# A change to a kernel

A Trainium2 kernel in raw Bass. Each change is traced through the code before it is run; then its result is given, and at the end why.

## The reference

~~~python
import numpy as np
import jax
import jax.numpy as jnp
def _softmax(x, axis=-1):
    return jax.nn.softmax(x, axis=axis)
def _gelu(x):
    return jax.nn.gelu(x, approximate=True)
def _silu(x):
    return jax.nn.silu(x)
def _sigmoid(x):
    return jax.nn.sigmoid(x)
def _layernorm(x, axis=-1, eps=1e-05):
    m = jnp.mean(x, axis=axis, keepdims=True)
    v = jnp.var(x, axis=axis, keepdims=True)
    return (x - m) / jnp.sqrt(v + eps)
def _scatter_add(tgt, idx, src, axis=0):
    return tgt.at[idx].add(src)
def _segment_sum(src, seg, n):
    return jax.ops.segment_sum(src, seg, n)
kernel_name = 'mk_adj_preln_d1_adj_r2_eeea70'
def setup_inputs(seed: int=0):
    np.random.seed(seed)
    _w = jnp.asarray
    def _rec_inputs():
        import jax
        import jax.numpy as jnp
        _gk = jax.random.key(seed)
        x = -0.0005207 + 1.001 * jax.random.normal(jax.random.fold_in(_gk, 1), (4096, 128), jnp.float32)
        _a = jax.random.bernoulli(jax.random.fold_in(_gk, 2), 0.00195312, (4096, 4096))
        adj = _a.astype(jnp.int32)
        return (x, adj)
    x, adj = _rec_inputs()
    def _L0_gnn_setup():
        import jax, jax.numpy as jnp
        import numpy as np
        ALPHA = 0.2
        MASK_VAL = -9000000000000000.0
        key = jax.random.key(seed)
        k1, k2, k3, k4 = jax.random.split(key, 4)
        N, Fin, Fout = (4096, 128, 128)
        h = jax.random.normal(k1, (N, Fin), dtype=jnp.float32)
        adj = jax.random.randint(k2, (N, N), 0, 2, dtype=jnp.int32)
        W = jax.random.normal(k3, (Fin, Fout), dtype=jnp.float32) * 0.06
        a = jax.random.normal(k4, (2 * Fout, 1), dtype=jnp.float32) * 0.06
        return {'h': h, 'adj': adj, 'W': W, 'a': a}
    _L0_gnn_all = _L0_gnn_setup()
    _L0_gnn_in = {k: v for k, v in _L0_gnn_all.items() if k in ('W', 'a')}
    del _L0_gnn_all
    return {'x': x, 'adj': adj, 'L0_gnn_W': _L0_gnn_in['W'], 'L0_gnn_a': _L0_gnn_in['a']}
def reference(x, adj, L0_gnn_W, L0_gnn_a):
    import jax
    import jax.numpy as jnp
    def _L0_gnn_ref(h, adj, W, a):
        import jax, jax.numpy as jnp
        import numpy as np
        ALPHA = 0.2
        MASK_VAL = -9000000000000000.0
        Fout = W.shape[1]
        Wh = h @ W
        a1, a2 = (a[:Fout, 0], a[Fout:, 0])
        e = (Wh @ a1)[:, None] + (Wh @ a2)[None, :]
        e = jnp.where(e > 0, e, ALPHA * e)
        e = jnp.where(adj > 0, e, MASK_VAL)
        attention = jax.nn.softmax(e, axis=1)
        h_prime = attention @ Wh
        return jax.nn.elu(h_prime)
    h = jnp.maximum(_layernorm(x, axis=-1), 0.0)
    x = x + _L0_gnn_ref(h, adj, L0_gnn_W, L0_gnn_a)
    return x
_drawn_inputs = setup_inputs
def setup_inputs(seed=0):
    import zlib
    import numpy as np
    out = dict(_drawn_inputs(seed))
    spreads = {}
    factors = {}
    for name, (base, spread) in spreads.items():
        noise = np.random.default_rng([zlib.crc32(name.encode()), seed]).standard_normal(out[name].shape)
        drawn = base * np.exp(spread * noise) if base else spread * noise
        out[name] = jnp.asarray(drawn.astype(out[name].dtype))
    for name, factor in factors.items():
        out[name] = (out[name] * factor).astype(out[name].dtype)
    return out
~~~

## The kernel

This version passes the check below. Parts that the changes do not touch are left out, as marked.

~~~python
from contextlib import ExitStack
import math
import concourse.bass as bass
from concourse import mybir
ALU = mybir.AluOpType
ACT = mybir.ActivationFunctionType
AX = mybir.AxisListType
F32 = mybir.dt.float32
F16 = mybir.dt.float16
BF16 = mybir.dt.bfloat16
I32 = mybir.dt.int32
U32 = mybir.dt.uint32
U8 = mybir.dt.uint8
P = 128
BT = 4
BLOCK = BT * P
CT = 2 * BT
CHUNK = CT * P
EPS = 1e-5
ALPHA = 0.2
B = 1.0 - ALPHA
LOG_WEIGHT = 7.5 * math.log(2.0)
LOG_VALUE = 10.0 * math.log(2.0)
SEED = 2.0 ** -50
WEIGHT_RANGE = (0.6, 60000.0)
VALUE_SQUARES = 60000.0 ** 2
VALUE_RMS = 4.0
MASKED = 9e15
RING = 4
WORDS = 4
PT = 3
def bass_graph_attention(nc: bass.Bass, x: bass.AP, adj: bass.AP, w: bass.AP, a: bass.AP, out: bass.AP):
    N, F = x.shape
    T = N // P
    NB = N // BLOCK
    G = NB // 2
    C = N // CHUNK
    U = NB
    V = F + 1
    W2 = F + 2
    VP = 160
    LO, HI = 0, 1
    BANKS = ((0, 3), (3, 6), (6, 8))
# ... lines 44 to 49 left out
    with ExitStack() as ctx:
        def sb(name, shape, dt):
            return ctx.enter_context(nc.sbuf_tensor(name, shape, dt))
        def ps(name, shape, dt):
            return ctx.enter_context(nc.psum_tensor(name, shape, dt))
        def sem(name):
            return ctx.enter_context(nc.semaphore(name))
        x_sb = sb("x_sb", [P, T, F], F32)
        raw = sb("raw", [P, RING, CT, BLOCK], I32)
        mask = sb("mask", [P, RING, CT, BLOCK], U8)
        words = sb("words", [P, WORDS, CHUNK], F32)
        g_row = sb("g_row", [P, N], F32)
        val = sb("val", [P, T, 2, VP], F16)
        wh_sb = sb("wh_sb", [P, T, W2], F32)
        h_t = sb("h_t", [P, 4, BLOCK], F32)
        hn = sb("hn", [P, 2, BT, F], F32)
        v32 = sb("v32", [P, 2, CT, F], F32)
# ... lines 67 to 89 left out
        dv = sb("dv", [P, T], F32)
        seed_row = sb("seed_row", [P, V], F32)
# ... lines 92 to 108 left out
        acc = ps("acc", [P, 4, 512], F32)
        mask_t = ps("mask_t", [P, 2, 2, 512], F32)
        aux = acc[:, 3, :]
# ... lines 112 to 116 left out
        def acc_tile(t):
            return acc[:, t // PT, (t % PT) * V:(t % PT + 1) * V]
        def acc_bank(k):
            t0, t1 = BANKS[k]
            return acc[:, k, 0:(t1 - t0) * V].rearrange("p (t v) -> p t v", v=V)
        def projected(bank, n):
            return bank[:, 0:n * W2].rearrange("p (t f) -> p t f", f=W2)
        def group(g):
            return slice(g * CT, (g + 1) * CT)
        def turned_bank(b):
            return mask_t[:, 1, b % 2, :]
        x_in = [sem(f"x_in{b}") for b in range(NB)]
        w_in = sem("w_in")
        raw_in = [[sem(f"raw_in{s}_{k}") for k in range(2)] for s in range(RING)]
        first_bytes = sem("first_bytes")
        act_bytes = sem("act_bytes")
# ... lines 133 to 138 left out
        consts = sem("consts")
# ... lines 140 to 145 left out
        hn_act = sem("hn_act")
# ... lines 147 to 152 left out
        ht_ready = sem("ht_ready")
        wh_ps = sem("wh_ps")
        wh_ready = sem("wh_ready")
        exps_ready = sem("exps_ready")
        word_ready = sem("word_ready")
        v32_first = sem("v32_first")
        v32_ready = sem("v32_ready")
        vh_ready = sem("vh_ready")
        vl_first = sem("vl_first")
        vl_ready = sem("vl_ready")
        z_ready = sem("z_ready")
        spread_ps = sem("spread_ps")
        grow_ready = sem("grow_ready")
        wh_sum = sem("wh_sum")
        mean_ps = sem("mean_ps")
        mean_ready = sem("mean_ready")
# ... lines 169 to 202 left out
        GEN_STEPS = 10
        OUT_DMAS = C - 1 + 4
        block = ctx.enter_context(nc.Block())
        def wait_bank(engine, c, k):
            if k < 2:
                engine.wait_ge(acc_done, 2 * c + k + 1)
            else:
                engine.wait_ge(words_free, U * BT * (c + 1))
        @block.sync
        def _(sp):
            def load_x(b):
                sp.dma_start(x_sb[:, b * BT:(b + 1) * BT, :], x_v[b]).then_inc(x_in[b], 16)
            def load_raw(n, k):
                sp.dma_start(raw[:, n % RING, k * BT:(k + 1) * BT], adj_v[n // U, k, n % U]).then_inc(raw_in[n % RING][k], 16)
            for b in range(4):
                load_x(b)
            load_raw(0, 0)
            for b in range(4, 6):
                load_x(b)
            load_raw(0, 1)
            for b in range(6, NB):
                load_x(b)
            for n in range(1, C * U):
                for k in range(2):
                    if n == RING and k == 0:
                        sp.wait_ge(first_bytes, 1)
                    elif n >= RING:
                        sp.wait_ge(act_bytes, 2 * (n - RING) + k)
                    load_raw(n, k)
            last = x_sb[:, (C - 1) * CT:C * CT]
            sp.wait_ge(last_res, 1)
            sp.dma_start(out_v[C - 1, :, 0, 0:3], last[:, 0:3]).then_inc(out_done, 16)
            sp.wait_ge(last_res, 2)
            sp.dma_start(out_v[C - 1, :, 0, 3:4], last[:, 3:4]).then_inc(out_done, 16)
            sp.dma_start(out_v[C - 1, :, 1, 0:2], last[:, 4:6]).then_inc(out_done, 16)
            sp.wait_ge(last_res, 3)
            sp.dma_start(out_v[C - 1, :, 1, 2:4], last[:, 6:8]).then_inc(out_done, 16)
            sp.wait_ge(general_ready, 1)
            with sp.If(sp.value_load(general[0:1, 0:1], min_val=0, max_val=1) > 0):
                sp.wait_ge(out_done, 16 * OUT_DMAS)
                with sp.Fori(0, NB) as b:
                    with sp.Fori(0, BT) as q:
                        sp.wait_ge(gen_res, b * BT + q + 1)
                        sp.nop(nofuse=True)
                        sp.dma_start(adj_rows, adj_rows_v[bass.ds(b, 1), :, bass.ds(q, 1)].rearrange("g p q j -> (g p q) j")
# ... lines 248 to 258 left out
        def _(pool):
            nc.gpsimd.memset(ident[:], 0.0).then_inc(ident_ready, 1)
            pool.wait_ge(ident_ready, 1)
            nc.gpsimd.affine_select(out=ident[:], in_=ident[:], compare_op=ALU.not_equal, fill=1.0, base=0,
                                    pattern=[[-1, P]], channel_multiplier=1).then_inc(ident_ready, 1)
            pool.wait_ge(ident_ready, 2)
            nc.gpsimd.tensor_copy(ident_b[:], ident[:]).then_inc(ident_ready, 1)
            nc.gpsimd.memset(ones[:], 1.0)
            nc.gpsimd.memset(seed_row[:], SEED).then_inc(consts, 1)
            pool.sem_inc(hp_ready, 1)
            def inverse_deviation(i, t0, t1):
                pool.wait_ge(var_ready, i + 1)
                nc.gpsimd.tensor_tensor(half_rstd[:, t0:t1], var4[:, t0:t1], minus_half[:, 0:t1 - t0], ALU.pow).then_inc(rstd_ready, 1)
            def centre(b):
                pool.wait_ge(mean_in, b // 2 + 2)
                pool.wait_ge(ht_ps, b - 1)
                for q in range(2, BT):
                    t = b * BT + q
                    last = nc.gpsimd.tensor_scalar(hn[:, b % 2, q], x_sb[:, t], -2.0, twice[:, t:t + 1], ALU.mult, ALU.add)
                last.then_inc(hn_pool, 1)
            def weigh(g):
                pool.wait_ge(z_ready, 2)
                if g == 2:
                    pool.wait_ge(vl_first, 2)
                if g == 3:
                    pool.wait_ge(vl_ready, 1)
                nc.gpsimd.tensor_tensor(v32[:, g % 2], wh_sb[:, group(g), 0:F],
                                        dv[:, group(g)].unsqueeze(2).broadcast_to([P, CT, F]), ALU.mult).then_inc(v32_ready, 1)
                pool.wait_ge(vh_ready, g + 2)
                nc.gpsimd.tensor_tensor(val[:, group(g), 1, 0:F], v32[:, g % 2], val[:, group(g), 0, 0:F], ALU.subtract
                                        ).then_inc(vl_ready, 1)
            inverse_deviation(0, 0, BT)
            inverse_deviation(1, BT, CT)
            for g in range(1, G):
                centre(2 * g)
                centre(2 * g + 1)
                inverse_deviation(g + 1, g * CT, (g + 1) * CT)
            for g in range(1, G):
                weigh(g)
            pool.wait_ge(vl_ready, G - 1)
            total = v32[:, 0]
            nc.gpsimd.tensor_tensor(total, wh_sb[:, group(0), 0:F], wh_sb[:, group(1), 0:F], ALU.add).then_inc(wh_sum, 1)
            for g in range(2, G):
                pool.wait_ge(wh_sum, g - 1)
                nc.gpsimd.tensor_tensor(total, total, wh_sb[:, group(g), 0:F], ALU.add).then_inc(wh_sum, 1)
            for i, n in enumerate((4, 2, 1)):
                pool.wait_ge(wh_sum, G - 1 + i)
                nc.gpsimd.tensor_tensor(total[:, 0:n], total[:, 0:n], total[:, n:2 * n], ALU.add).then_inc(wh_sum, 1)
            def tail(c):
                pool.wait_ge(rz_ready, c + 1)
                nc.gpsimd.tensor_tensor(hp[:], num[:, :, 0:F], rz[:].unsqueeze(2).broadcast_to([P, CT, F]), ALU.mult
                                        ).then_inc(hp_ready, 1)
                pool.wait_ge(hp_ready, c + 2)
                pool.nop(nofuse=True)
                nc.gpsimd.tensor_scalar(neg[:], hp[:], 0.0, None, ALU.min).then_inc(neg_ready, 1)
                pool.wait_ge(pos_ready, c + 1)
                nc.gpsimd.tensor_tensor(hp[:], hp[:], x_sb[:, group(c)], ALU.add).then_inc(sum_ready, 1)
                pool.wait_ge(res_ready, c + 1)
            pool.wait_ge(squares_ready, G)
# ... lines 318 to 333 left out
        def _(act):
# ... lines 335 to 338 left out
            def centre(b):
                act.wait_ge(mean_in, b + 1 if b < 2 else b // 2 + 2)
                if b >= 2:
                    act.wait_ge(ht_ps, b - 1)
                for q in range(2) if b >= 2 else range(2, BT):
                    t = b * BT + q
                    last = nc.scalar.activation(hn[:, b % 2, q], x_sb[:, t], ACT.Identity, scale=-2.0, bias=twice[:, t:t + 1])
                last.then_inc(hn_act, 1)
            def rectify(b):
                act.wait_ge(ht_ps, b + 1)
                if b >= 4:
                    act.wait_ge(wh_ps, 3 * (b // 2 - 2) + 3)
                nc.scalar.activation(h_t[:, b % 4], turned_bank(b), ACT.Relu, scale=-1.0).then_inc(ht_ready, 1)
            def exponentials(g0, g1):
                act.wait_ge(wh_ready, 3 * g1)
                tt = slice(g0 * CT, g1 * CT)
                f1, f2 = (wh_sb[:, tt, F + u] for u in range(2))
                for row, f, scale, bias in ((gq[:, 0, tt], f1, -B, log_weight), (gq[:, 1, tt], f2, B, log_weight),
                                            (dv[:, tt], f2, ALPHA, log_value)):
                    nc.scalar.activation(row, f, ACT.Exp, scale=scale, bias=bias[:, 0:1]).then_inc(exps_ready, 1)
            def high_values(g, t0, t1):
                if g == 0:
                    act.wait_ge(v32_first, t1 // BT)
                else:
                    act.wait_ge(v32_ready, g)
                nc.scalar.copy(val[:, g * CT + t0:g * CT + t1, 0, 0:F], v32[:, g % 2, t0:t1]).then_inc(vh_ready, 1)
            def to_bytes(c, u, k):
                n = c * U + u
                act.wait_ge(raw_in[u % RING][k], (2 * c + u // RING + 1) * 16)
                if n >= RING:
                    act.wait_ge(turned, n - RING + 1)
                nc.scalar.activation(mask[:, u % RING, k * BT:(k + 1) * BT], raw[:, u % RING, k * BT:(k + 1) * BT], ACT.Sigmoid,
                                     scale=64.0, bias=step_bias[:, 0:1]).then_inc(act_bytes, 1)
            def row_copy(g, k):
                act.wait_ge(spread_ps, 2 * g + k + 1)
                nc.scalar.copy(g_row[:, g * CHUNK + k * 512:g * CHUNK + (k + 1) * 512], mask_t[:, 0, k, :] if g == 0 else aux
                               ).then_inc(grow_ready, 1)
            def square(g):
                if g >= 1:
                    act.wait_ge(squares_ready, g)
                nc.scalar.activation(neg[:], val[:, group(g), 0, 0:F], ACT.Square, accum_out=squares[:, g:g + 1]
                                     ).then_inc(squares_ready, 1)
            centre(0)
            centre(1)
            act.wait_ge(wt_ps, 1)
            nc.scalar.copy(wa_t[:], aux[:, 0:W2]).then_inc(wt_ready, 1)
            rectify(0)
            act.wait_ge(wa_ps, 1)
            nc.scalar.copy(w_sb[:, F:W2], aux[:, F:W2]).then_inc(wa_ready, 1)
            rectify(1)
            centre(2)
# ... lines 390 to 392 left out
            rectify(3)
            row_copy(0, 0)
            row_copy(0, 1)
            high_values(0, 0, BT)
            to_bytes(0, 0, 1)
            centre(4)
            centre(5)
            rectify(4)
            rectify(5)
            high_values(0, BT, CT)
            centre(6)
            centre(7)
            to_bytes(0, 1, 0)
            rectify(6)
            rectify(7)
            to_bytes(0, 1, 1)
            exponentials(1, G)
            to_bytes(0, 2, 0)
            to_bytes(0, 2, 1)
            high_values(1, 0, CT)
            to_bytes(0, 3, 0)
            high_values(2, 0, CT)
            to_bytes(0, 3, 1)
            high_values(3, 0, CT)
            for i in range(2 * (G - 1)):
                row_copy(1 + i // 2, i % 2)
                to_bytes(0, 4 + i // 2, i % 2)
            to_bytes(0, 7, 0)
            to_bytes(0, 7, 1)
            act.wait_ge(vh_ready, 2 + G - 1)
            for g in range(G):
                square(g)
            def tail(c):
                act.wait_ge(neg_ready, c + 1)
                nc.scalar.activation(hp[:], hp[:], ACT.Relu).then_inc(pos_ready, 1)
                nc.scalar.activation(neg[:], neg[:], ACT.Exp).then_inc(ex_ready, 1)
            def store(c):
                act.wait_ge(res_ready, c + 1)
                act.dma_start(out_v[c].rearrange("p b q f -> p b (q f)"),
                              x_sb[:, group(c)].rearrange("p (b q) f -> p b (q f)", b=2)).then_inc(out_done, 16)
            for c in range(1, C):
                for u in range(6):
                    for k in range(2):
                        to_bytes(c, u, k)
                tail(c - 1)
# ... lines 438 to 465 left out
        def _(dve):
            links = [0]
            def link(ins):
                links[0] += 1
                ins.then_inc(dve_chain, 1)
                dve.wait_ge(dve_chain, links[0])
# ... lines 472 to 476 left out
            def row_halves(b):
                dve.wait_ge(x_in[b], 16)
                for t in range(b * BT, (b + 1) * BT):
                    last = nc.vector.bn_stats(stats[:, t, :], x_sb[:, t, :])
                return last
            def moments(i, t0, t1):
                tt = slice(t0, t1)
                nc.vector.tensor_tensor(twice[:, tt], stats[:, tt, 1], stats[:, tt, 4], ALU.add).then_inc(mean_in, 1)
                link(nc.vector.tensor_tensor(apart[:, tt], stats[:, tt, 1], stats[:, tt, 4], ALU.subtract))
                nc.vector.scalar_tensor_tensor(spread_sq[:, tt], stats[:, tt, 2], F * EPS, stats[:, tt, 5], ALU.add, ALU.add)
                link(nc.vector.tensor_tensor(apart[:, tt], apart[:, tt], apart[:, tt], ALU.mult))
                nc.vector.scalar_tensor_tensor(var4[:, tt], spread_sq[:, tt], 4.0 / F, apart[:, tt], ALU.mult, ALU.add
                                               ).then_inc(var_ready, 1)
            def centre(b):
                dve.wait_ge(mean_in, b + 1)
                for q in range(2):
                    t = b * BT + q
                    last = nc.vector.tensor_scalar(hn[:, b % 2, q], x_sb[:, t], -2.0, twice[:, t:t + 1], ALU.mult, ALU.add)
                last.then_inc(hn_dve, 1)
            def keep_projected(g, k):
                t0, t1 = BANKS[k]
                tt = slice(g * CT + t0, g * CT + t1)
                dve.wait_ge(wh_ps, 3 * g + k + 1)
                dve.wait_ge(rstd_ready, g + 2 if g else 1 + (t1 > BT))
                nc.vector.tensor_tensor(wh_sb[:, tt], projected(acc[:, k, :], t1 - t0),
                                        half_rstd[:, tt].unsqueeze(2).broadcast_to([P, t1 - t0, W2]), ALU.mult).then_inc(wh_ready, 1)
            def make_words(g0, g1, exps):
                tt = slice(g0 * CT, g1 * CT)
                dve.wait_ge(exps_ready, exps - 1)
                link(nc.vector.tensor_scalar(gq_hi[:, :, tt].bitcast(U32), gq[:, :, tt].bitcast(U32), 0xFFFFE000, None,
                                             ALU.bitwise_and))
                nc.vector.tensor_copy(gq_word_h[:, :, tt, HI], gq_hi[:, :, tt]).then_inc(word_ready, 1)
                nc.vector.tensor_tensor(gq_word_h[:, :, tt, LO], gq[:, :, tt], gq_hi[:, :, tt], ALU.subtract).then_inc(word_ready, 1)
            def split_weights_sums(g0, g1, exps):
                tt = slice(g0 * CT, g1 * CT)
                dve.wait_ge(exps_ready, exps)
                link(nc.vector.tensor_copy(val[:, tt, 0, F], dv[:, tt]))
                nc.vector.tensor_tensor(val[:, tt, 1, F], dv[:, tt], val[:, tt, 0, F], ALU.subtract).then_inc(z_ready, 1)
            def first_values(k):
                tt = slice(k * BT, (k + 1) * BT)
                dve.wait_ge(exps_ready, 3)
                nc.vector.tensor_tensor(v32[:, 0, tt], wh_sb[:, tt, 0:F], dv[:, tt].unsqueeze(2).broadcast_to([P, BT, F]), ALU.mult
                                        ).then_inc(v32_first, 1)
            def first_low_values(k):
                tt = slice(k * BT, (k + 1) * BT)
                dve.wait_ge(vh_ready, k + 1)
                nc.vector.tensor_tensor(val[:, tt, 1, 0:F], v32[:, 0, tt], val[:, tt, 0, 0:F], ALU.subtract).then_inc(vl_first, 1)
            def weights(c, u, q):
                n = c * U + u
                if q % 2 == 0:
                    if q == 0:
                        dve.wait_ge(turned, n + 1)
                if n >= 1:
                    dve.wait_ge(words_free, 4 * n + q - WORDS + 1)
                t = u * BT + q
                nc.vector.scalar_tensor_tensor(words[:, q], g_row[:, c * CHUNK:(c + 1) * CHUNK], gq_word[:, 1, t:t + 1],
                                               maskt_bytes[:, u % 2, q // 2, :, q % 2], ALU.max, ALU.mult).then_inc(words_ready, 1)
            def take_sums(c):
                dve.wait_ge(hp_ready, c + 1)
                for k, (t0, t1) in enumerate(BANKS):
                    wait_bank(dve, c, k)
                    nc.vector.tensor_tensor(num[:, t0:t1], acc_bank(k), seed_row[:].unsqueeze(1).broadcast_to([P, t1 - t0, V]), ALU.add
                                            ).then_inc(acc_free, 1)
                dve.wait_ge(acc_free, 3 * c + 3)
                nc.vector.reciprocal(rz[:], num[:, :, F]).then_inc(rz_ready, 1)
            def result(c):
                dve.wait_ge(ex_ready, c + 1)
                dve.wait_ge(sum_ready, c + 1)
                nc.vector.scalar_tensor_tensor(x_sb[:, group(c)], neg[:], -1.0, hp[:], ALU.add, ALU.add
                                               ).then_inc(res_ready, 1)
# ... lines 547 to 552 left out
            moments(2, CT, 2 * CT)
            for k in range(3):
                keep_projected(0, k)
            dve.wait_ge(raw_in[0][0], 16)
            nc.vector.tensor_scalar(mask[:, 0, 0:BT], raw[:, 0, 0:BT], 0, None, ALU.is_gt).then_inc(first_bytes, 1)
            make_words(0, 1, 3)
            first_values(0)
            split_weights_sums(0, 1, 3)
            row_halves(4)
            link(row_halves(5))
            moments(3, 2 * CT, 3 * CT)
            first_low_values(0)
            first_values(1)
            for k in range(3):
                keep_projected(1, k)
            row_halves(6)
            link(row_halves(7))
            moments(4, 3 * CT, 4 * CT)
            first_low_values(1)
            for k in range(3):
                keep_projected(2, k)
            dve.wait_ge(grow_ready, 2)
            weights(0, 0, 0)
            weights(0, 0, 1)
            for k in range(3):
                keep_projected(3, k)
            weights(0, 0, 2)
            weights(0, 0, 3)
            for u in range(1, U):
                for q in range(BT):
                    if (u, q) == (1, 2):
                        make_words(1, G, 6)
                        split_weights_sums(1, G, 6)
                        dve.wait_ge(word_ready, 4)
                    if (u, q) == (7, 2):
                        dve.wait_ge(mean_ps, 1)
                        dve.wait_ge(consts, 6)
                        nc.vector.tensor_scalar(seed_row[:, 0:F], aux[:, 0:F], SEED / N, None, ALU.mult).then_inc(mean_ready, 1)
                    weights(0, u, q)
            dve.wait_ge(mean_ready, 1)
            for c in range(1, C):
                dve.wait_ge(grow_ready, 2 * c + 2)
                for u in range(U):
                    for q in range(BT):
# ... lines 597 to 602 left out
            W = 2 * T
# ... lines 604 to 610 left out
            def last_result(k):
                t0, t1 = BANKS[k]
                dve.wait_ge(last_ex, k + 1)
                nc.vector.scalar_tensor_tensor(x_sb[:, last + t0:last + t1], neg[:, t0:t1], 1.0, hp[:, t0:t1], ALU.min, ALU.add
                                               ).then_inc(last_res, 1)
# ... lines 616 to 636 left out
            with dve.If(dve.value_load(general[0:1, 0:1], min_val=0, max_val=1) > 0):
# ... lines 638 to 640 left out
                with dve.Fori(0, T) as t:
                    step = [0]
                    def then(ins):
                        step[0] += 1
                        ins.then_inc(gen_step, 1)
                        dve.wait_ge(gen_step, t * GEN_STEPS + step[0])
# ... lines 647 to 657 left out
                    for half in range(2):
                        dve.wait_ge(gen_turned, 2 * t + half + 1)
                        nc.vector.tensor_copy(keep[:, half * N // 2:(half + 1) * N // 2].rearrange("p (b j) -> p b j", j=512),
                                              acc[:]).then_inc(gen_copied, 1)
                    dve.wait_ge(gen_exp, t + 1)
                    then(nc.vector.reciprocal(row_sum[:, 1:2], row_sum[:, 0:1]))
                    dve.wait_ge(gen_prod, t + 1)
                    then(nc.vector.tensor_scalar(hp_tile, mask_t[:, 1, 1, 0:F], row_sum[:, 1:2], None, ALU.mult))
                    nc.vector.tensor_scalar(neg_tile, hp_tile, 0.0, None, ALU.min).then_inc(gen_neg, 1)
                    then(nc.vector.tensor_scalar(pos_tile, hp_tile, 0.0, None, ALU.max))
                    then(nc.vector.tensor_tensor(pos_tile, pos_tile, x_tile, ALU.add))
# ... lines 669 to 672 left out
        def _(pe):
            pe.wait_ge(ident_ready, 3)
            pe.wait_ge(consts, 6)
            def turn_x(b):
                pe.wait_ge(hn_act, b + 1)
                if b < 2:
                    pe.wait_ge(hn_dve, b + 1)
                else:
                    pe.wait_ge(hn_pool, b - 1)
                    pe.wait_ge(ht_ready, b - 1)
                for q in range(BT):
                    last = nc.tensor.transpose(turned_bank(b)[:, q * P:(q + 1) * P], hn[:, b % 2, q], ident[:])
                last.then_inc(ht_ps, 1)
            def project(g, k):
                t0, t1 = BANKS[k]
                pe.wait_ge(ht_ready, 2 * g + 1 + (t1 > BT))
                if g >= 1:
                    pe.wait_ge(wh_ready, 3 * (g - 1) + k + 1)
                bank = projected(acc[:, k, :], PT)
                for t in range(t0, t1):
                    last = nc.tensor.matmul(bank[:, t - t0], h_t[:, (2 * g + t // BT) % 4, (t % BT) * P:(t % BT + 1) * P], w_sb[:],
                                            start=True, stop=True)
                last.then_inc(wh_ps, 1)
            def spread_words(g, k):
                pe.wait_ge(word_ready, 4 if g else 2)
                bank = mask_t[:, 0, k, :] if g == 0 else aux
                for q in range(BT):
                    t = g * CT + k * BT + q
                    last = nc.tensor.transpose(bank[:, q * P:(q + 1) * P], gq_word[:, 0, t:t + 1].broadcast_to([P, P]), ident[:])
                last.then_inc(spread_ps, 1)
            def turn(c, u):
                n = c * U + u
                pe.wait_ge(act_bytes, 2 * n + 1)
                if n >= 2:
                    pe.wait_ge(words_ready, 4 * (n - 1))
                for h in range(2):
                    for t in range(CT):
                        last = nc.tensor.transpose(maskt_pairs[:, u % 2, h, t * P:(t + 1) * P], mask_pairs[:, u % RING, t, :, h], ident_b[:])
                last.then_inc(turned, 1)
            def product(c, u, q):
                n = c * U + u
                first = (u, q) == (0, 0)
                pe.wait_ge(words_ready, 4 * n + q + 1)
                tile = u * BT + q
                for t in range(CT):
                    if first and t % PT == 0:
                        if c == 0:
                            pe.wait_ge(wh_ready, 3 * (G - 1) + t // PT + 1)
                        else:
                            pe.wait_ge(acc_free, 3 * (c - 1) + t // PT + 1)
                    high = words_h[:, q, t * P:(t + 1) * P, HI]
                    low = words_h[:, q, t * P:(t + 1) * P, LO]
                    nc.tensor.matmul(acc_tile(t), high, val[:, tile, 0, 0:V], start=first and t % PT == 0, stop=False, skip_group_check=True)
                    nc.tensor.matmul(acc_tile(t), high, val[:, tile, 1, 0:V], start=False, stop=False, skip_group_check=True)
                    last = nc.tensor.matmul(acc_tile(t), low, val[:, tile, 0, 0:V], start=False, stop=False, skip_group_check=True)
                    if (u, q) == (U - 1, BT - 1) and t in (2, 5):
                        last.then_inc(acc_done, 1)
                last.then_inc(words_free, 1)
# ... lines 731 to 744 left out
            def keep_awake(n):
                for _ in range(n):
                    nc.tensor.matmul(mask_t[:, 0, 0, :], ident_b[:], ident_b[:].unsqueeze(1).broadcast_to([P, BT, P]), start=True, stop=True)
# ... lines 748 to 750 left out
            nc.tensor.transpose(aux[:, 0:F], w_sb[:, 0:F], ident[:])
            nc.tensor.transpose(aux[:, F:W2], a_sb[:], ident[0:2, 0:2]).then_inc(wt_ps, 1)
            keep_awake(2)
            pe.wait_ge(wt_ready, 1)
            nc.tensor.matmul(aux[:, F:W2], wa_t[:, 0:F], wa_t[:, F:W2], start=True, stop=True).then_inc(wa_ps, 1)
            turn_x(1)
            pe.wait_ge(wa_ready, 1)
# ... lines 758 to 764 left out
            spread_words(0, 1)
            for k in range(3):
                project(1, k)
            turn_x(4)
            turn_x(5)
            pe.wait_ge(grow_ready, 2)
            pe.wait_ge(first_bytes, 1)
            turn(0, 0)
            for k in range(3):
                project(2, k)
            turn_x(6)
            turn_x(7)
            for k in range(3):
                project(3, k)
            for u in range(U):
                if u == 0:
                    pe.wait_ge(z_ready, 1)
                if u == 2:
                    pe.wait_ge(z_ready, 2)
                if u < 2:
                    pe.wait_ge(vl_first, u + 1)
                elif u % 2 == 0:
                    pe.wait_ge(vl_ready, u // 2)
                if u >= U // 2:
                    turn(0, u + 1)
                for q in range(BT):
                    product(0, u, q)
                    if q == 1 and u < U // 2:
                        if u == 0:
                            pe.wait_ge(ht_ready, NB)
                        turn(0, u + 1)
                    if u in (2, 3, 4) and q % 2 == 0:
                        i = 2 * (u - 2) + q // 2
                        if i >= 1:
                            pe.wait_ge(grow_ready, 2 + i)
                        spread_words(1 + i // 2, i % 2)
                    if (u, q) == (6, 3):
                        pe.wait_ge(grow_ready, 2 * G)
                        pe.wait_ge(wh_sum, G + 2)
                        nc.tensor.matmul(aux[:, 0:F], ones[:].broadcast_to([P, P]), v32[:, 0, 0], start=True, stop=True
                                         ).then_inc(mean_ps, 1)
            for c in range(1, C):
                for u in range(U):
# ... lines 808 to 813 left out
            pe.wait_ge(check_ready, 1)
            pe.wait_ge(mean_ready, 1)
            nc.tensor.matmul(aux[0:1, 0:2], ones[:], check[:], start=True, stop=True).then_inc(check_ps, 1)
            pe.wait_ge(general_ready, 1)
            with pe.If(pe.value_load(general[0:1, 0:1], min_val=0, max_val=1) > 0):
# ... lines 819 to 835 left out
_INS = ['x', 'adj', 'L0_gnn_W', 'L0_gnn_a']
_OUTS = [((4096, 128), 'float32')]
def kernel(**inputs):
# ... lines 839 to 844 left out
    for name in _INS:
        a = _np.ascontiguousarray(inputs[name])
        arrays[f"in_{name}_dram"] = a
        args.append(nc.dram_tensor(f"in_{name}_dram", a.shape, _mybir.dt.from_np(a.dtype), kind="ExternalInput").ap())
    for i, (shape, dtype) in enumerate(_OUTS):
        dt = _mybir.dt.from_np(_np.dtype(dtype))
        args.append(nc.dram_tensor(f"out_{i}_dram", shape, dt, kind="ExternalOutput").ap())
# ... lines 852 to 856 left out
~~~

## The check

Each version is built for the chip and then run in the instruction-level simulator with its race detector on. The run must end, and the outputs must be finite and agree with the reference within bounds. A version can fail by a data race, a semaphore race, a deadlock, NaN or inf, wrong values, a read of memory that it has not written, or a refusal by the build. The simulator fills memory that was never written with NaN and refuses most reads of bytes that still belong to an earlier tile.

## Change 1, to the kernel above

~~~diff
--- before.py
+++ after.py
@@ -124,7 +124,9 @@
         def group(g):
             return slice(g * CT, (g + 1) * CT)
         def turned_bank(b):
-            return mask_t[:, 1, b % 2, :]
+            return mask_t[:, 1, b % 2, :] if b < 6 else aux
+        def projected_bank(g, k):
+            return acc[:, k, :] if g < 3 else aux
         x_in = [sem(f"x_in{b}") for b in range(NB)]
         w_in = sem("w_in")
         raw_in = [[sem(f"raw_in{s}_{k}") for k in range(2)] for s in range(RING)]
@@ -158,6 +160,7 @@
         v32_first = sem("v32_first")
         v32_ready = sem("v32_ready")
         vh_ready = sem("vh_ready")
+        vh_first = sem("vh_first")
         vl_first = sem("vl_first")
         vl_ready = sem("vl_ready")
         z_ready = sem("z_ready")
@@ -216,18 +219,19 @@
                 sp.dma_start(raw[:, n % RING, k * BT:(k + 1) * BT], adj_v[n // U, k, n % U]).then_inc(raw_in[n % RING][k], 16)
             for b in range(4):
                 load_x(b)
-            load_raw(0, 0)
+            for k in range(2):
+                load_raw(0, k)
             for b in range(4, 6):
                 load_x(b)
-            load_raw(0, 1)
-            for b in range(6, NB):
-                load_x(b)
             for n in range(1, C * U):
+                if n == 2:
+                    for b in range(6, NB):
+                        load_x(b)
                 for k in range(2):
-                    if n == RING and k == 0:
-                        sp.wait_ge(first_bytes, 1)
-                    elif n >= RING:
-                        sp.wait_ge(act_bytes, 2 * (n - RING) + k)
+                    if n == RING:
+                        sp.wait_ge(first_bytes, k + 1)
+                    elif n > RING:
+                        sp.wait_ge(act_bytes, 2 * (n - RING) + k - 1)
                     load_raw(n, k)
             last = x_sb[:, (C - 1) * CT:C * CT]
             sp.wait_ge(last_res, 1)
@@ -272,30 +276,40 @@
             def centre(b):
                 pool.wait_ge(mean_in, b // 2 + 2)
                 pool.wait_ge(ht_ps, b - 1)
-                for q in range(2, BT):
+                for q in range(2 if b < 6 else 0, BT):
                     t = b * BT + q
                     last = nc.gpsimd.tensor_scalar(hn[:, b % 2, q], x_sb[:, t], -2.0, twice[:, t:t + 1], ALU.mult, ALU.add)
                 last.then_inc(hn_pool, 1)
-            def weigh(g):
-                pool.wait_ge(z_ready, 2)
-                if g == 2:
-                    pool.wait_ge(vl_first, 2)
-                if g == 3:
-                    pool.wait_ge(vl_ready, 1)
-                nc.gpsimd.tensor_tensor(v32[:, g % 2], wh_sb[:, group(g), 0:F],
-                                        dv[:, group(g)].unsqueeze(2).broadcast_to([P, CT, F]), ALU.mult).then_inc(v32_ready, 1)
-                pool.wait_ge(vh_ready, g + 2)
-                nc.gpsimd.tensor_tensor(val[:, group(g), 1, 0:F], v32[:, g % 2], val[:, group(g), 0, 0:F], ALU.subtract
-                                        ).then_inc(vl_ready, 1)
+            def values(b):
+                tt = slice(b * BT, (b + 1) * BT)
+                nc.gpsimd.tensor_tensor(v32[:, b % 2, 0:BT], wh_sb[:, tt, 0:F], dv[:, tt].unsqueeze(2).broadcast_to([P, BT, F]), ALU.mult
+                                        ).then_inc(v32_ready, 1)
+                pool.wait_ge(v32_ready, b)
+                nc.gpsimd.tensor_copy(val[:, tt, 0, 0:F], v32[:, b % 2, 0:BT]).then_inc(vh_ready, 1)
+                pool.wait_ge(vh_ready, b)
+                nc.gpsimd.tensor_tensor(val[:, tt, 1, 0:F], v32[:, b % 2, 0:BT], val[:, tt, 0, 0:F], ALU.subtract).then_inc(vl_ready, 1)
             inverse_deviation(0, 0, BT)
             inverse_deviation(1, BT, CT)
-            for g in range(1, G):
+            for g in (1, 2):
                 centre(2 * g)
                 centre(2 * g + 1)
                 inverse_deviation(g + 1, g * CT, (g + 1) * CT)
-            for g in range(1, G):
-                weigh(g)
-            pool.wait_ge(vl_ready, G - 1)
+                if g == 1:
+                    pool.wait_ge(z_ready, 1)
+                    pool.wait_ge(first_bytes, 2)
+                    values(1)
+            pool.wait_ge(z_ready, 2)
+            values(2)
+            values(3)
+            centre(6)
+            centre(7)
+            inverse_deviation(4, 3 * CT, 4 * CT)
+            values(4)
+            values(5)
+            pool.wait_ge(z_ready, 3)
+            values(6)
+            values(7)
+            pool.wait_ge(vl_ready, NB - 1)
             total = v32[:, 0]
             nc.gpsimd.tensor_tensor(total, wh_sb[:, group(0), 0:F], wh_sb[:, group(1), 0:F], ALU.add).then_inc(wh_sum, 1)
             for g in range(2, G):
@@ -356,12 +370,9 @@
                 for row, f, scale, bias in ((gq[:, 0, tt], f1, -B, log_weight), (gq[:, 1, tt], f2, B, log_weight),
                                             (dv[:, tt], f2, ALPHA, log_value)):
                     nc.scalar.activation(row, f, ACT.Exp, scale=scale, bias=bias[:, 0:1]).then_inc(exps_ready, 1)
-            def high_values(g, t0, t1):
-                if g == 0:
-                    act.wait_ge(v32_first, t1 // BT)
-                else:
-                    act.wait_ge(v32_ready, g)
-                nc.scalar.copy(val[:, g * CT + t0:g * CT + t1, 0, 0:F], v32[:, g % 2, t0:t1]).then_inc(vh_ready, 1)
+            def first_high_values():
+                act.wait_ge(v32_first, 1)
+                nc.scalar.copy(val[:, 0:BT, 0, 0:F], v32[:, 0, 0:BT]).then_inc(vh_first, 1)
             def to_bytes(c, u, k):
                 n = c * U + u
                 act.wait_ge(raw_in[u % RING][k], (2 * c + u // RING + 1) * 16)
@@ -393,33 +404,35 @@
             rectify(3)
             row_copy(0, 0)
             row_copy(0, 1)
-            high_values(0, 0, BT)
-            to_bytes(0, 0, 1)
+            first_high_values()
+            to_bytes(0, 1, 0)
             centre(4)
             centre(5)
             rectify(4)
             rectify(5)
-            high_values(0, BT, CT)
-            centre(6)
-            centre(7)
-            to_bytes(0, 1, 0)
+            to_bytes(0, 1, 1)
+            exponentials(1, G - 1)
+            for u in (2, 3):
+                for k in range(2):
+                    to_bytes(0, u, k)
+            to_bytes(0, 4, 0)
             rectify(6)
+            to_bytes(0, 4, 1)
             rectify(7)
-            to_bytes(0, 1, 1)
-            exponentials(1, G)
-            to_bytes(0, 2, 0)
-            to_bytes(0, 2, 1)
-            high_values(1, 0, CT)
-            to_bytes(0, 3, 0)
-            high_values(2, 0, CT)
-            to_bytes(0, 3, 1)
-            high_values(3, 0, CT)
-            for i in range(2 * (G - 1)):
-                row_copy(1 + i // 2, i % 2)
-                to_bytes(0, 4 + i // 2, i % 2)
-            to_bytes(0, 7, 0)
-            to_bytes(0, 7, 1)
-            act.wait_ge(vh_ready, 2 + G - 1)
+            for u in (5, 6):
+                for k in range(2):
+                    to_bytes(0, u, k)
+            exponentials(G - 1, G)
+            for k in range(2):
+                to_bytes(0, 7, k)
+            for g in (1, 2):
+                for k in range(2):
+                    row_copy(g, k)
+            for k in range(2):
+                to_bytes(1, 0, k)
+            for k in range(2):
+                row_copy(3, k)
+            act.wait_ge(vh_ready, NB - 1)
             for g in range(G):
                 square(g)
             def tail(c):
@@ -431,7 +444,7 @@
                 act.dma_start(out_v[c].rearrange("p b q f -> p b (q f)"),
                               x_sb[:, group(c)].rearrange("p (b q) f -> p b (q f)", b=2)).then_inc(out_done, 16)
             for c in range(1, C):
-                for u in range(6):
+                for u in range(1 if c == 1 else 0, 6):
                     for k in range(2):
                         to_bytes(c, u, k)
                 tail(c - 1)
@@ -498,7 +511,7 @@
                 tt = slice(g * CT + t0, g * CT + t1)
                 dve.wait_ge(wh_ps, 3 * g + k + 1)
                 dve.wait_ge(rstd_ready, g + 2 if g else 1 + (t1 > BT))
-                nc.vector.tensor_tensor(wh_sb[:, tt], projected(acc[:, k, :], t1 - t0),
+                nc.vector.tensor_tensor(wh_sb[:, tt], projected(projected_bank(g, k), t1 - t0),
                                         half_rstd[:, tt].unsqueeze(2).broadcast_to([P, t1 - t0, W2]), ALU.mult).then_inc(wh_ready, 1)
             def make_words(g0, g1, exps):
                 tt = slice(g0 * CT, g1 * CT)
@@ -512,15 +525,13 @@
                 dve.wait_ge(exps_ready, exps)
                 link(nc.vector.tensor_copy(val[:, tt, 0, F], dv[:, tt]))
                 nc.vector.tensor_tensor(val[:, tt, 1, F], dv[:, tt], val[:, tt, 0, F], ALU.subtract).then_inc(z_ready, 1)
-            def first_values(k):
-                tt = slice(k * BT, (k + 1) * BT)
+            def first_values():
                 dve.wait_ge(exps_ready, 3)
-                nc.vector.tensor_tensor(v32[:, 0, tt], wh_sb[:, tt, 0:F], dv[:, tt].unsqueeze(2).broadcast_to([P, BT, F]), ALU.mult
+                nc.vector.tensor_tensor(v32[:, 0, 0:BT], wh_sb[:, 0:BT, 0:F], dv[:, 0:BT].unsqueeze(2).broadcast_to([P, BT, F]), ALU.mult
                                         ).then_inc(v32_first, 1)
-            def first_low_values(k):
-                tt = slice(k * BT, (k + 1) * BT)
-                dve.wait_ge(vh_ready, k + 1)
-                nc.vector.tensor_tensor(val[:, tt, 1, 0:F], v32[:, 0, tt], val[:, tt, 0, 0:F], ALU.subtract).then_inc(vl_first, 1)
+            def first_low_values():
+                dve.wait_ge(vh_first, 1)
+                nc.vector.tensor_tensor(val[:, 0:BT, 1, 0:F], v32[:, 0, 0:BT], val[:, 0:BT, 0, 0:F], ALU.subtract).then_inc(vl_first, 1)
             def weights(c, u, q):
                 n = c * U + u
                 if q % 2 == 0:
@@ -553,42 +564,45 @@
             moments(2, CT, 2 * CT)
             for k in range(3):
                 keep_projected(0, k)
-            dve.wait_ge(raw_in[0][0], 16)
-            nc.vector.tensor_scalar(mask[:, 0, 0:BT], raw[:, 0, 0:BT], 0, None, ALU.is_gt).then_inc(first_bytes, 1)
-            make_words(0, 1, 3)
-            first_values(0)
+            for k in range(2):
+                dve.wait_ge(raw_in[0][k], 16)
+                nc.vector.tensor_scalar(mask[:, 0, k * BT:(k + 1) * BT], raw[:, 0, k * BT:(k + 1) * BT], 0, None, ALU.is_gt
+                                        ).then_inc(first_bytes, 1)
+                if k == 0:
+                    make_words(0, 1, 3)
+            first_values()
             split_weights_sums(0, 1, 3)
             row_halves(4)
             link(row_halves(5))
             moments(3, 2 * CT, 3 * CT)
-            first_low_values(0)
-            first_values(1)
+            first_low_values()
             for k in range(3):
                 keep_projected(1, k)
-            row_halves(6)
-            link(row_halves(7))
-            moments(4, 3 * CT, 4 * CT)
-            first_low_values(1)
+            dve.wait_ge(grow_ready, 2)
+            weights(0, 0, 0)
             for k in range(3):
                 keep_projected(2, k)
-            dve.wait_ge(grow_ready, 2)
-            weights(0, 0, 0)
-            weights(0, 0, 1)
-            for k in range(3):
-                keep_projected(3, k)
-            weights(0, 0, 2)
-            weights(0, 0, 3)
-            for u in range(1, U):
-                for q in range(BT):
-                    if (u, q) == (1, 2):
-                        make_words(1, G, 6)
-                        split_weights_sums(1, G, 6)
-                        dve.wait_ge(word_ready, 4)
-                    if (u, q) == (7, 2):
-                        dve.wait_ge(mean_ps, 1)
-                        dve.wait_ge(consts, 6)
-                        nc.vector.tensor_scalar(seed_row[:, 0:F], aux[:, 0:F], SEED / N, None, ALU.mult).then_inc(mean_ready, 1)
-                    weights(0, u, q)
+            for w in range(1, U * BT):
+                u, q = w // BT, w % BT
+                weights(0, u, q)
+                if w == 4:
+                    make_words(1, G - 1, 6)
+                    split_weights_sums(1, G - 1, 6)
+                    dve.wait_ge(word_ready, 4)
+                if w in (5, 7):
+                    last = row_halves(6 + (w - 5) // 2)
+                if w == 7:
+                    link(last)
+                    moments(4, 3 * CT, 4 * CT)
+                if w in (16, 18, 20):
+                    keep_projected(3, (w - 16) // 2)
+                if w == 23:
+                    make_words(G - 1, G, 9)
+                    split_weights_sums(G - 1, G, 9)
+                    dve.wait_ge(word_ready, 6)
+            dve.wait_ge(mean_ps, 1)
+            dve.wait_ge(consts, 6)
+            nc.vector.tensor_scalar(seed_row[:, 0:F], aux[:, 0:F], SEED / N, None, ALU.mult).then_inc(mean_ready, 1)
             dve.wait_ge(mean_ready, 1)
             for c in range(1, C):
                 dve.wait_ge(grow_ready, 2 * c + 2)
@@ -674,27 +688,34 @@
             pe.wait_ge(ident_ready, 3)
             pe.wait_ge(consts, 6)
             def turn_x(b):
-                pe.wait_ge(hn_act, b + 1)
                 if b < 2:
                     pe.wait_ge(hn_dve, b + 1)
                 else:
                     pe.wait_ge(hn_pool, b - 1)
-                    pe.wait_ge(ht_ready, b - 1)
+                if b < 6:
+                    pe.wait_ge(hn_act, b + 1)
+                if b >= 2:
+                    pe.wait_ge(ht_ready, b - 1 if b < 6 else b)
                 for q in range(BT):
                     last = nc.tensor.transpose(turned_bank(b)[:, q * P:(q + 1) * P], hn[:, b % 2, q], ident[:])
                 last.then_inc(ht_ps, 1)
             def project(g, k):
                 t0, t1 = BANKS[k]
-                pe.wait_ge(ht_ready, 2 * g + 1 + (t1 > BT))
-                if g >= 1:
+                if g == 3 and k == 0:
+                    pe.wait_ge(ht_ready, NB)
+                else:
+                    pe.wait_ge(ht_ready, 2 * g + 1 + (t1 > BT))
+                if g in (1, 2):
                     pe.wait_ge(wh_ready, 3 * (g - 1) + k + 1)
-                bank = projected(acc[:, k, :], PT)
+                if g == 3 and k >= 1:
+                    pe.wait_ge(wh_ready, 3 * g + k)
+                bank = projected(projected_bank(g, k), PT)
                 for t in range(t0, t1):
                     last = nc.tensor.matmul(bank[:, t - t0], h_t[:, (2 * g + t // BT) % 4, (t % BT) * P:(t % BT + 1) * P], w_sb[:],
                                             start=True, stop=True)
                 last.then_inc(wh_ps, 1)
             def spread_words(g, k):
-                pe.wait_ge(word_ready, 4 if g else 2)
+                pe.wait_ge(word_ready, (2, 4, 4, 6)[g])
                 bank = mask_t[:, 0, k, :] if g == 0 else aux
                 for q in range(BT):
                     t = g * CT + k * BT + q
@@ -702,7 +723,10 @@
                 last.then_inc(spread_ps, 1)
             def turn(c, u):
                 n = c * U + u
-                pe.wait_ge(act_bytes, 2 * n + 1)
+                if n:
+                    pe.wait_ge(act_bytes, 2 * n)
+                else:
+                    pe.wait_ge(first_bytes, 2)
                 if n >= 2:
                     pe.wait_ge(words_ready, 4 * (n - 1))
                 for h in range(2):
@@ -717,7 +741,7 @@
                 for t in range(CT):
                     if first and t % PT == 0:
                         if c == 0:
-                            pe.wait_ge(wh_ready, 3 * (G - 1) + t // PT + 1)
+                            pe.wait_ge(wh_ready, 3 * (G - 2) + t // PT + 1)
                         else:
                             pe.wait_ge(acc_free, 3 * (c - 1) + t // PT + 1)
                     high = words_h[:, q, t * P:(t + 1) * P, HI]
@@ -765,40 +789,42 @@
             spread_words(0, 1)
             for k in range(3):
                 project(1, k)
+            pe.wait_ge(grow_ready, 2)
+            turn(0, 0)
             turn_x(4)
             turn_x(5)
-            pe.wait_ge(grow_ready, 2)
-            pe.wait_ge(first_bytes, 1)
-            turn(0, 0)
             for k in range(3):
                 project(2, k)
-            turn_x(6)
-            turn_x(7)
-            for k in range(3):
-                project(3, k)
             for u in range(U):
+                if u % 2 == 0:
+                    pe.wait_ge(z_ready, (0, 2, 2, 3)[u // 2] or 1)
                 if u == 0:
-                    pe.wait_ge(z_ready, 1)
-                if u == 2:
-                    pe.wait_ge(z_ready, 2)
-                if u < 2:
-                    pe.wait_ge(vl_first, u + 1)
-                elif u % 2 == 0:
-                    pe.wait_ge(vl_ready, u // 2)
+                    pe.wait_ge(vl_first, 1)
+                else:
+                    pe.wait_ge(vl_ready, u)
                 if u >= U // 2:
                     turn(0, u + 1)
                 for q in range(BT):
                     product(0, u, q)
+                    w = u * BT + q
                     if q == 1 and u < U // 2:
                         if u == 0:
-                            pe.wait_ge(ht_ready, NB)
+                            pe.wait_ge(ht_ready, 6)
                         turn(0, u + 1)
-                    if u in (2, 3, 4) and q % 2 == 0:
-                        i = 2 * (u - 2) + q // 2
-                        if i >= 1:
+                    if w == 9:
+                        turn_x(6)
+                    if w == 11:
+                        turn_x(7)
+                    if w in (13, 15, 17):
+                        project(3, (w - 13) // 2)
+                    if w in (19, 20, 21, 22, 25, 27):
+                        i = (19, 20, 21, 22, 25, 27).index(w)
+                        if i == 0:
+                            pe.wait_ge(wh_ready, 3 * G)
+                        else:
                             pe.wait_ge(grow_ready, 2 + i)
                         spread_words(1 + i // 2, i % 2)
-                    if (u, q) == (6, 3):
+                    if w == 29:
                         pe.wait_ge(grow_ready, 2 * G)
                         pe.wait_ge(wh_sum, G + 2)
                         nc.tensor.matmul(aux[:, 0:F], ones[:].broadcast_to([P, P]), v32[:, 0, 0], start=True, stop=True
~~~

### Trace

1. Inventory by hunk.
- `turned_bank` sends b=6,7 to `aux` (acc bank 3). `projected_bank` sends g=3 there.
- New semaphore `vh_first`.
- SP: `raw` load order, `x` loads 6 and 7 at n=2, new `first_bytes`/`act_bytes` thresholds.
- Pool: full `centre(6)`, `centre(7)`; `values(b)` replaces `weigh(g)` on `v32[:, b % 2, 0:BT]`.
- ACT: `first_high_values`, reordered `to_bytes`, two `exponentials` calls, late `row_copy`, early `to_bytes(1,0,k)`.
- DVE: both first mask halves, one `first_values`, interleaved projection work, mean after the loop.
- PE: thresholds in `turn_x`, `project`, `spread_words`, `turn`, `product`, and a new interleave at w=9..29.

2. Byte counters. ACT no longer converts slot 0 of n=0, so after `to_bytes` of n both halves, `act_bytes` is 2n. `turn` waits 2n: n=1 gives 2, n=4 gives 8, n=8 gives 16. The sixteenth increment is `to_bytes(1, 0, 1)`, now issued before the row copies of group 3, and the c=1 loop starts at u=1 so it is not repeated. SP reloads n=5,k=0 at 1, which is `to_bytes(0,1,0)`; n=8 at 7 and 8, which are n=4; n=31,k=1 at 54, which is n=27,k=1. For n=4 the readers are the two DVE compares, and `first_bytes` k+1 covers them. `to_bytes(1,0,k)` waits raw count 48, the third load of slot 0, and `turned` 5, the last reader of that mask slot. The counts agree.

3. Can the aux bank be overwritten while being read? Its sequence is:
- `turn_x(6)` waits `ht_ready` 6. ACT is FIFO in the Trainium skill's VectorE/ScalarE queue statement, so its older aux copies are finished.
- `turn_x(7)` waits `ht_ready` 7, so `rectify(6)` has read aux.
- `project(3,0)` waits 8, so `rectify(7)` has too.
- `project(3,1)`, `project(3,2)` wait `wh_ready` 10 and 11, the preceding `keep_projected`.
- The first spread waits 12; later ones wait `grow_ready` 3 to 7; the mean matmul waits 8.
- DVE reads on `mean_ps`, and the check matmul waits `mean_ready`.
Each writer waits for the preceding reader. Width is 3*130=390 columns for projection and 512 for transposes, inside the bank. The `start=True` clears reach only that bank, as the PSUM skill describes, so open sums in banks 0..2 keep their bits.

4. Banks 0..2. `product(0,0,0)` waits `wh_ready` 7, 8, 9, which are `keep_projected(2,k)`; group 3 no longer uses those banks. `project(1..2,k)` still wait for the former group. For mask_t's second half, `turn(0,1)` waits `ht_ready` 6, enough since b=6,7 left it. `turn(0,0)` follows `grow_ready` 2, so both spread rows are copied.

5. `hn` and `h_t`. `hn_act` reaches 6 and is not required for b=6,7; `hn_pool` runs 1..6 and `turn_x(b)` asks b-1. Pool's `centre(6)` waits `ht_ps` 5, so `turn_x(4)` has consumed slot 0, including ACT's quarters. `rectify(6)` waits `wh_ps` 6, so `project(1)` has released `h_t` slots 2 and 3.

6. `v32` reuse, where explicit waits were removed. `values(2)` overwrites slot 0, read by ACT's copy and DVE's `first_low_values`. The copy raises `vh_first`, DVE waits for it, subtracts, and later raises `z_ready` 2 on the same FIFO queue; Pool waits for 2. `values(3)` overwrites slot 1, read by `values(1)`'s subtract: before it Pool has waited `vh_ready` 2, raised by an instruction after that subtract. Is that completion order on Pool? Each core works its own 16 partitions and takes N+1 only after its share of N, and the increment needs all eight, so the earlier subtract is done. Slots for b=4..7 repeat this. `total = v32[:, 0]` waits `vl_ready` 7.

7. Readiness of operands. `values(1)` reads wh tiles 4..7 and dv after `z_ready` 1, whose producer waited `exps_ready` 3. Groups 1 and 2 stand behind `z_ready` 2 (exps 6, `wh_ready` 9), group 3 behind 3 (exps 9, `wh_ready` 12). `word_ready` ends at 6; `spread_words(3)` asks 6. Scalars for tiles 8..23 come at w=4, before w=8; tiles 24..31 at w=23. PE's V reads wait `vl_first` 1, then `vl_ready` u, and z values 1, 2, 2, 3. `vh_ready` 7 before the squares covers values 1..7 and, through `vh_first` and `z_ready` 2, ACT's own copy of tiles 0..3. The new Pool copy is SBUF fp32 to fp16, with no PSUM operand.

8. Does the interleave lock up? At w=4 DVE needs `turned` 2, issued after product 1, and `exps_ready` 6, for which ACT needs only `wh_ready` 9, already passed. Pool's `values(2)`, `values(3)` then run. Moments 4 follow weight 7, `centre(6)` follows, and PE's w=9 `turn_x(6)` can pass. ACT reaches `rectify(6)` after `to_bytes(0,4,0)`, which needs `turned` 1. `turn(0,4)` at w=13 wants `act_bytes` 8; `rectify(6)` in between only needs w=9's transpose. After w=15 PE waits `wh_ready` 10, raised by DVE after weight 16; that weight needs `words_free` 13 and `turned` 5, both already issued by PE. After w=17 it needs weight 18, hence product 14. After w=19 it needs weight 20, hence product 16 and `turned` 6.

9. Last trips. `turn(0,6)` at w=20 wants `act_bytes` 12, reached before ACT's `exponentials(3, 4)` blocks on `wh_ready` 12. At w=20 PE wants `grow_ready` 3, so ACT must pass `to_bytes(0,7)`, needing `turned` 4. Row copies follow spreads at 19..22. Weight 23 needs product 19 and yields words and z for w=24, 25. `turn(0,8)` at w=28 wants `to_bytes(1,0)`, which ACT issued before waiting on w=25's spread. The mean at w=29 wants `wh_sum` 6, Pool's 1+2+3, and `grow_ready` 8. DVE waits for `mean_ps` only after weight 31, which needs product 27. No cycle closes.

10. DVE's new name `last = row_halves(...)` meets `last_result`, which uses `last` as an integer. Its assignment is in lines left out. An assignment inside the DVE body just above that helper would restore it; no printed line shows otherwise. The uses in left-out kernel and last_product lines cannot be tested for shifted counts.

11. Weighing: no printed line produces a fault. The riskiest access is the shared aux bank, closed by `pe.wait_ge(ht_ready, b - 1 if b < 6 else b)` and the `wh_ready` 10..12 waits; next is `v32` slot 0, closed by `z_ready` 2. The forecast is a pass, with residual risk in the unseen lines.

Verdict before the run: it passes the check (chance of passing: 84 in 100).

### Result

The version passed the check. It also gave the right result on a Trainium2 chip.

## Why change 1 passed

A near version failed with a data race:

~~~text
PsumBankConflict: PSUM bank conflict (core 0): PE WRITE(acc) and the earlier Activation READ(acc) both use PSUM bank 3, partitions 0-31, and nothing orders them: the earlier instruction is Activation instruction #42 and engine PE is only synchronized with Activation instructions through #41.
Prior Instruction I-472 : ACT Activation wait:S[wh_ps]>=6 out=[dt.float32@h_t_set+1536:[[2048, 128], [1, 512]]] in=[dt.float32@acc_set+1536:[[2048, 128], [1, 512]], 0, -1, 0] func=ActivationFunctionType.Relu  update:S[ht_ready]++1
[cut]
~~~

From that version to this one:

~~~diff
--- before.py
+++ after.py
@@ -702,5 +702,8 @@
             def project(g, k):
                 t0, t1 = BANKS[k]
-                pe.wait_ge(ht_ready, 2 * g + 1 + (t1 > BT))
+                if g == 3 and k == 0:
+                    pe.wait_ge(ht_ready, NB)
+                else:
+                    pe.wait_ge(ht_ready, 2 * g + 1 + (t1 > BT))
                 if g in (1, 2):
                     pe.wait_ge(wh_ready, 3 * (g - 1) + k + 1)
~~~

The weakest point is PSUM bank 3, `aux`, which change 1 gives to block 6 and 7's transposes and then to group 3's projection. `project(3, 0)` multiplies only tiles of block 6, so its operand needs `ht_ready` 7. The old formula gives exactly that: 2*3 + 1 + (3 > 4) = 7. But `rectify(7)` still reads `aux` until it raises `ht_ready` to 8, and `turned_bank(7)` is now the bank that the projection writes. `pe.wait_ge(ht_ready, NB)` waits for 8 and orders them.

The near version lacked that branch. Its message fits: the ACT read is Relu with `wh_ps>=6`, output `h_t_set+1536` (slot 3) and input `acc_set+1536` (bank 3), which is `rectify(7)`. PE is synchronized only through #41, likely `to_bytes(0, 4, 1)`, the eighth `act_bytes`, which `turn(0, 4)` awaits just before `project(3, 0)` at w = 13. The printed part of the message does not name the PE instruction, but the repair changes only the wait of `project(3, 0)`.

The rule is the message's and the PSUM page's: two engines must not touch one bank and quadrant at once. Before change 1 the transposes lay in `mask_t` and the projection in `acc[:, k, :]`, so 7 was enough. The passing version also ran right on a chip.

The trace in hindsight. The forecast was right, and its reason is the real one. Step 3 decided it: "`project(3,0)` waits 8, so `rectify(7)` has too" is the very order whose absence failed the near version. Step 11 names the bank but lists other waits as closing it, without this one.

Step 8 is false in "rectify(6) in between only needs w=9's transpose": it also waits `wh_ps` 3*(3-2)+3 = 6, which step 5 had counted; `project(1, 2)` raises it earlier, so no cycle follows.

Step 10 rested on left-out lines; the result settles that the name `last` does no harm and that the unseen counts agree on the path that the run took.

To carry over. When a change moves both a producer's output and the next writer into one PSUM bank, check that the writer's wait covers the last reader of that bank, and not only the readiness of its own operands.
